# A change to a kernel

A Trainium2 kernel in raw Bass. Each change is traced through the code before it is run; then its result is given, and at the end why.

## The inputs

From the reference program:

~~~python
kernel_name = 'mk_perceiver_d2_seqx_r2_81bd69'
~~~

The reference program's inputs, by name, type and shape:

~~~text
x: float32 [4, 128, 512]
ctx_1024: float32 [4, 2048, 512]
mask_BxS2_bk0: bool [4, 2048]
L0_xattn_Wq: float32 [512, 512]
L0_xattn_bq: float32 [512]
L0_xattn_Wk: float32 [512, 512]
L0_xattn_bk: float32 [512]
L0_xattn_Wv: float32 [512, 512]
L0_xattn_bv: float32 [512]
L0_xattn_Wo: float32 [512, 512]
L0_xattn_bo: float32 [512]
L0_attn_mask: bool [1024, 1024]
L0_attn_Wq: float32 [512, 512]
L0_attn_bq: float32 [512]
L0_attn_Wk: float32 [512, 512]
L0_attn_bk: float32 [512]
L0_attn_Wv: float32 [512, 512]
L0_attn_bv: float32 [512]
L0_attn_Wo: float32 [512, 512]
L0_attn_bo: float32 [512]
L0_ffn_clip_x: float32 [1]
L0_ffn_clip_down: float32 [1]
L0_ffn_w_gate: float32 [1408, 512]
L0_ffn_w_up: float32 [1408, 512]
L0_ffn_w_down: float32 [512, 1408]
L1_xattn_ln_x_g: float32 [512]
L1_xattn_ln_x_b: float32 [512]
L1_xattn_ln_l_g: float32 [512]
L1_xattn_ln_l_b: float32 [512]
L1_xattn_Wq: float32 [512, 1024]
L1_xattn_Wkv: float32 [512, 2048]
L1_xattn_Wout: float32 [1024, 512]
L1_xattn_ln_o_g: float32 [512]
L1_xattn_ln_o_b: float32 [512]
L1_attn_W_qkv: float32 [1536, 512]
L1_attn_b_qkv: float32 [1536]
L1_ffn_w1: float32 [512, 2048]
L1_ffn_b1: float32 [2048]
L1_ffn_w2: float32 [2048, 512]
L1_ffn_b2: float32 [512]
~~~

## The kernel

This version passes the check below. Parts that the changes do not touch are left out, as marked.

~~~python
from contextlib import ExitStack
import concourse.bass as bass
from concourse import mybir
P = 128
B = 4
D = 512
KT = D // P
SKV = 2048
CH = 512
NCH = B * SKV // CH
H = 16
F0 = 1408
# ... lines 13 to 52 left out
def layer_norm(nc, g, name, src, z, zT=None, affine=None, loads=(), clear=None, turns=None, copies=None):
    with ExitStack() as ctx:
# ... lines 55 to 57 left out
        stats_done, moments_done, var_done = m.sem("stats_done"), m.sem("moments_done"), m.sem("var_done")
        std_done, rstd_done, z_done = m.sem("std_done"), m.sem("rstd_done"), m.sem("z_done")
        turned, copied_a, copied_v = m.sem("turned"), m.sem("copied_a"), m.sem("copied_v")
        with nc.Block() as block:
            @block.sync
            def _(sp):
                load(sp, loads)
            if clear is not None:
                @block.gpsimd
                def _(pool):
                    clear(pool)
            @block.vector
            def _(dve):
                for b in range(B):
                    nc.vector.bn_stats(stats[:, b, :], src[:, b, :]).then_inc(stats_done, 1)
                for b in range(B):
                    dve.wait_ge(stats_done, b + 1)
# ... lines 75 to 79 left out
                dve.wait_ge(rstd_done, 1)
                for b in range(B):
                    nc.vector.tensor_scalar(z[:, b, :], src[:, b, :], mv[:, b, 0:1], rstd[:, b:b + 1],
                                            ALU.subtract, ALU.mult).then_inc(z_done, 1)
                if zT is not None:
                    for k in (2, 3):
                        dve.wait_ge(turned, k + 1)
                        if affine is None:
                            nc.vector.tensor_copy(zT[:, k, :], g.PS[:, k, :]).then_inc(copied_v, 1)
                        else:
                            nc.vector.tensor_scalar(zT[:, k, :], g.PS[:, k, :], affine[0][:, k:k + 1],
                                                    affine[1][:, k:k + 1], ALU.mult, ALU.add)\
                                .then_inc(copied_v, 1)
            @block.scalar
            def _(act):
                if copies is not None:
                    copies(act, 0)
                act.wait_ge(var_done, 1)
                nc.scalar.activation(std[:], veps[:], ACT.Sqrt).then_inc(std_done, 1)
                if copies is not None:
                    copies(act, 1)
                if zT is not None:
                    for k in (0, 1):
                        act.wait_ge(turned, k + 1)
                        if affine is None:
                            nc.scalar.copy(zT[:, k, :], g.PS[:, k, :]).then_inc(copied_a, 1)
                        else:
                            nc.scalar.activation(zT[:, k, :], g.PS[:, k, :], ACT.Identity,
                                                 bias=affine[1][:, k:k + 1], scale=affine[0][:, k:k + 1])\
                                .then_inc(copied_a, 1)
            if turns is not None:
                @block.tensor
                def _(pe):
                    turns(pe)
# ... lines 114 to 119 stand in the diff
                            t = nc.tensor.transpose(g.PS[:, k, b * P:(b + 1) * P],
# ... lines 121 to 126 stand in the diff
def transpose_rows(nc, g, name, src, dst, tiles):
    with ExitStack() as ctx:
        m = Memory(nc, ctx, name)
        turned, copied_a, copied_v = m.sem("turned"), m.sem("copied_a"), m.sem("copied_v")
        with nc.Block() as block:
            @block.tensor
            def _(pe):
                for k in range(tiles):
                    for b in range(B):
                        t = nc.tensor.transpose(g.PS[:, k, b * P:(b + 1) * P],
                                                src[:, b, k * P:(k + 1) * P], g.ident[:])
                    t.then_inc(turned, 1)
            @block.scalar
            def _(act):
                for k in range(0, tiles, 2):
                    act.wait_ge(turned, k + 1)
                    nc.scalar.copy(dst[:, k, :], g.PS[:, k, :]).then_inc(copied_a, 1)
            @block.vector
            def _(dve):
                for k in range(1, tiles, 2):
                    dve.wait_ge(turned, k + 1)
                    nc.vector.tensor_copy(dst[:, k, :], g.PS[:, k, :]).then_inc(copied_v, 1)
def add_product(nc, g, name, a, w, bias, loaded, largest=None, shifts=None, wholes=None):
    with ExitStack() as ctx:
        m = Memory(nc, ctx, name)
        aT = m.sb("aT", [P, KT, D])
        turned, copied_a, copied_v = m.sem("turned"), m.sem("copied_a"), m.sem("copied_v")
        product, based, added = m.sem("product"), m.sem("based"), m.sem("added")
        with nc.Block() as block:
            @block.tensor
            def _(pe):
                for k in range(KT):
                    for b in range(B):
# ... lines 160 to 165 stand in the diff
                for b in range(B):
                    for k in range(KT):
                        mm = nc.tensor.matmul(g.PS[:, 4 + b, :], aT[:, k, b * P:(b + 1) * P], w[:, k, :],
                                              start=(k == 0), stop=(k == KT - 1))
                    mm.then_inc(product, 1)
            @block.scalar
            def _(act):
                for k in (0, 2):
                    act.wait_ge(turned, k + 1)
                    nc.scalar.copy(aT[:, k, :], g.PS[:, k, :]).then_inc(copied_a, 1)
                if shifts is not None:
                    shifts(act)
            if wholes is not None:
                @block.gpsimd
                def _(pool):
                    wholes(pool)
            @block.vector
            def _(dve):
                for k in (1, 3):
                    dve.wait_ge(turned, k + 1)
                    nc.vector.tensor_copy(aT[:, k, :], g.PS[:, k, :]).then_inc(copied_v, 1)
                dve.wait_ge(loaded, 32)
                for b in range(B):
                    nc.vector.tensor_tensor(g.x[:, b, :], g.x[:, b, :], bias[:], ALU.add).then_inc(based, 1)
                dve.wait_ge(based, B)
                if largest is not None:
                    largest(dve)
                for b in range(B):
                    dve.wait_ge(product, b + 1)
                    nc.vector.tensor_tensor(g.x[:, b, :], g.PS[:, 4 + b, :], g.x[:, b, :], ALU.add)\
                        .then_inc(added, 1)
def context_attention_0(nc, g, d):
    DH, HG, W = D // H, 4, 33
    UNITS = 8
    S0, J0, O0 = 0, 4, 6
    ROWS = 3 * DH + 2
    COPIES = 3 * HG
    with ExitStack() as ctx:
# ... lines 204 to 513 left out
                        mm.then_inc(outputs, 1)
                    LAG = 3
                    pe.wait_ge(loaded, 48)
                    for f in range(KT):
                        for k in range(KT):
                            mm = nc.tensor.matmul(g.PS[:, f, :], wq[:, k, f * P:(f + 1) * P], zT[:, k, :],
                                                  start=(k == 0), stop=(k == KT - 1))
                        mm.then_inc(product, 1)
                    for n in range(8):
                        pe.wait_ge(w_lo_done, 1 if n < 4 else 2)
                        project(0, n)
                        if n == 2:
                            for f in range(KT):
                                pe.wait_ge(q_done, f + 1)
                                nc.tensor.matmul(g.PS[0:HG, f, :], bkm[:, f, :], qf[:, f, :], start=True, stop=True)\
                                    .then_inc(key_bias, 1)
                    pe.wait_ge(ones_set, 6)
                    for c in range(NCH):
                        for u in range(UNITS):
                            score(c, u)
                            if c + 1 < NCH:
                                project(c + 1, u)
                            if before(c, u, LAG):
                                output(*before(c, u, LAG))
                    for u in range(UNITS - LAG, UNITS):
                        output(NCH - 1, u)
        with ExitStack() as sub:
            s = Memory(nc, sub, "a0o")
            a = s.sb("a", [P, B, D])
            wo, bo, out_loaded = s.sb("wo", [P, KT, D]), s.sb("bo", [P, D]), s.sem("out_loaded")
            rec, bv = s.sb("rec", [P, B, H]), s.sb("bv", [P, D])
            loaded, rec_done, mul_done, a_done = s.sem("loaded"), s.sem("rec_done"), s.sem("mul_done"), s.sem("a_done")
            with nc.Block() as block:
                @block.sync
                def _(sp):
# ... lines 549 to 554 stand in the diff
                    dve.wait_ge(rec_done, 1)
                    for b in range(B):
                        nc.vector.tensor_tensor(a[:, b, :].rearrange("p (h n) -> p h n", h=H), acc[:, b, :, 0:DH],
                                                rec[:, b, :].unsqueeze(2).to_broadcast([P, H, DH]), ALU.mult)\
                            .then_inc(mul_done, 1)
                    dve.wait_ge(loaded, 16)
                    for b in range(B):
                        dve.wait_ge(mul_done, b + 1)
                        nc.vector.tensor_tensor(a[:, b, :], a[:, b, :], bv[:], ALU.add).then_inc(a_done, 1)
            add_product(nc, g, "a0p", a, wo, bo, out_loaded)
def linear_attention_0(nc, g, d, qw):
    DH, HG, W = D // H, 4, 33
    with ExitStack() as ctx:
        m = Memory(nc, ctx, "l0")
        q, k, v = m.sb("q", [P, B, KT, HG * P]), m.sb("k", [P, KT, D]), m.sb("v", [P, B, H, W])
        with ExitStack() as sub:
            s = Memory(nc, sub, "l0q")
            z, zT = q[:, 0, :, :], s.sb("zT", [P, KT, D])
            w = s.sb("w", [P, 2, KT, D])
            bias, bv = s.sb("bias", [P, 2, KT]), s.sb("bv", [P, D])
            ex, pos = [g.next[:, 2 * i:2 * i + 2, :].rearrange("p i n -> p (i n)").bitcast(F32)
                       .rearrange("p (k n) -> p k n", k=2 * KT) for i in range(2)]
            w_in = [s.sem(f"w_in{i}") for i in range(3)]
            product, neg_done, exp_done, pos_done, phi_done = s.sem("product"), s.sem("neg_done"), s.sem("exp_done"), s.sem("pos_done"), s.sem("phi_done")
            cleared, v_done = s.sem("cleared"), s.sem("v_done")
            def weights(i, name):
                return w[:, i % 2, :, :].rearrange("p k n -> p (k n)"), d[name], w_in[i]
            layer_norm(nc, g, "l0ln", g.x, z, zT,
                       loads=[weights(0, "L0a_wqT"), (bias[:, 0, :], d["L0a_bq"], w_in[0]),
                              weights(1, "L0a_wkT"), (bias[:, 1, :], d["L0a_bk"], w_in[1]),
                              (bv[:], d["L0a_bv"].broadcast_to([P, D]), w_in[2])])
            with nc.Block() as block:
                @block.sync
                def _(sp):
                    qw.load(sp, d, "w_gate")
                    sp.wait_ge(product, KT)
                    load(sp, [weights(2, "L0a_wvT")])
                    qw.load(sp, d, "w_up")
                @block.gpsimd
                def _(pool):
                    nc.gpsimd.memset(q[:], 0.0).then_inc(cleared, 1)
                    nc.gpsimd.memset(v[:, :, :, W - 1:W], 1.0).then_inc(cleared, 1)
                    nc.gpsimd.memset(qw.round[:], ROUND).then_inc(qw.round_set, 1)
                @block.tensor
                def _(pe):
                    for i in range(2):
                        pe.wait_ge(w_in[i], 32)
                        for f in range(KT):
                            for t in range(KT):
                                mm = nc.tensor.matmul(g.PS[:, 4 * i + f, :], w[:, i, t, f * P:(f + 1) * P],
                                                      zT[:, t, :], start=(t == 0), stop=(t == KT - 1))
                            mm.then_inc(product, 1)
                    pe.wait_ge(w_in[2], 32)
                    for b in range(B):
                        pe.wait_ge(pos_done, b + 1)
                        for t in range(KT):
                            mm = nc.tensor.matmul(g.PS[:, b, :], zT[:, t, b * P:(b + 1) * P], w[:, 0, t, :],
                                                  start=(t == 0), stop=(t == KT - 1))
                        mm.then_inc(product, 1)
                @block.scalar
                def _(act):
                    for n in range(2 * KT):
                        act.wait_ge(neg_done, n + 1)
                        nc.scalar.activation(ex[:, n, :], ex[:, n, :], ACT.Exp).then_inc(exp_done, 1)
# ... lines 619 to 662 left out
        with ExitStack() as sub:
# ... lines 664 to 667 left out
            outputs, den_done, rec_done, a_done = s.sem("outputs"), s.sem("den_done"), s.sem("rec_done"), s.sem("a_done")
            def out_bank(b, f):
                return 4 + 2 * (b % 2) + f // 2
            with nc.Block() as block:
                @block.sync
                def _(sp):
                    load(sp, [(tri[:], d["tri"], tri_in),
                              (wo[:].rearrange("p k n -> p (k n)"), d["L0a_woT"], out_loaded),
                              (bo[:], d["L0a_bo"].broadcast_to([P, D]), out_loaded)])
                    qw.load(sp, d, "w_down")
                @block.scalar
                def _(act):
                    qw.shift(act, "w_gate")
                    qw.shift(act, "w_up")
                @block.gpsimd
                def _(pool):
                    qw.whole(pool, "w_gate")
                    qw.whole(pool, "w_up")
# ... lines 686 to 710 left out
                def _(dve):
                    def normalise(b):
                        dve.wait_ge(outputs, KT * (b + 1))
                        for half in range(2):
# ... lines 715 to 719 left out
                            nc.vector.reciprocal(rec[:, b, hs], den[:, b, hs]).then_inc(rec_done, 1)
                            dve.wait_ge(rec_done, 2 * b + half + 1)
# ... lines 722 to 744 left out
class QuantisedWeights:
# ... lines 746 to 801 left out
    def turn(self, g, pe, name, i, bank):
        o = self.tiled(self.ints(name), name)
        pe.wait_ge(self.int_done, self.BEFORE[name] + (KT if name == "w_down" else i + 1))
        out = g.PS[:, bank, 0:256].bitcast(BF16)
        for k in range(KT):
            src = o[:, k, i * P:(i + 1) * P] if name == "w_down" else o[:, i, k * P:(k + 1) * P]
            t = self.nc.tensor.transpose(out[:, k * P:(k + 1) * P], src, g.identb[:])
        t.then_inc(self.turned, 1)
    def keep(self, g, act, name, i, bank):
        act.wait_ge(self.turned, FT0 * self.NAMES.index(name) + i + 1)
        out = g.PS[:, bank, 0:256].bitcast(BF16)
# ... lines 813 to 817 left out
def quantised_ffn_0(nc, g, d, qw):
    with ExitStack() as ctx:
# ... lines 820 to 854 left out
        with nc.Block() as block:
            @block.gpsimd
            def _(pool):
                nc.gpsimd.memset(ones[:], 1.0).then_inc(ones_set, 1)
                pool.wait_ge(top_done, 1)
                nc.gpsimd.partition_all_reduce(tops[:, 0:1], top[:, 0:1], P, reduced_max).then_inc(all_done, 1)
                hi, lo = g.next_weights[0]
                pool.wait_ge(diag_done, KT)
                pool.wait_ge(raw_in[0], 16)
                nc.gpsimd.tensor_scalar(raw[:, 0, :], raw[:, 0, :], W_SCALE, 0.0, ALU.mult, ALU.add).then_inc(scaled, 1)
                pool.wait_ge(scaled, 1)
                nc.gpsimd.tensor_scalar(hi[:], raw[:, 0, :], 1.0, 0.0, ALU.mult, ALU.add).then_inc(w_hi_done, 1)
                pool.wait_ge(w_hi_done, 1)
                nc.gpsimd.tensor_tensor(lo[:], raw[:, 0, :], hi[:], ALU.subtract).then_inc(w_lo_done, 1)
                hi, lo = g.next_weights[1]
                pool.wait_ge(wv_hi_done, 4)
                nc.gpsimd.tensor_tensor(lo[:], raw[:, 1, :], hi[:], ALU.subtract).then_inc(w_lo_done, 1)
                pool.wait_ge(top_done, 2)
                nc.gpsimd.partition_all_reduce(tops[:, 1:2], top[:, 1:2], P, reduced_max).then_inc(all_done, 1)
# ... lines 874 to 964 left out
            def _(pe):
# ... lines 966 to 969 left out
                for b in range(B):
                    pe.wait_ge(zq_done, b + 1)
                    for k in range(KT):
                        t = nc.tensor.transpose(g.PS[:, k, 0:256].bitcast(BF16)[:, b * P:(b + 1) * P],
                                                zq[:, b, k * P:(k + 1) * P], g.identb[:])
# ... lines 975 to 1011 left out
def context_attention_1(nc, g, d):
    HF, DH, W = 2, 64, 65
    FT = H // HF
# ... lines 1015 to 1045 left out
    with ExitStack() as ctx:
        m_ = Memory(nc, ctx, "a1")
        q_hi, q_lo = m_.sb("q_hi", [P, B, FT, P], F16), m_.sb("q_lo", [P, B, FT, P], F16)
# ... lines 1049 to 1054 left out
        with ExitStack() as sub:
            s = Memory(nc, sub, "a1q")
            lT, wq, wq_in = s.sb("lT", [P, KT, D]), s.sb("wq", [P, KT, H * DH]), s.sem("wq_in")
            with ExitStack() as sub2:
# ... lines 1059 to 1062 left out
                loaded, made = s2.sem("loaded"), s2.sem("made")
                with nc.Block() as block:
                    @block.sync
                    def _(sp):
                        sp.dma_start(gl[:], d["L1x_gl"]).then_inc(loaded, 16)
                        sp.dma_start(bl[:], d["L1x_bl"]).then_inc(loaded, 16)
                        sp.dma_start(cols[:, 0, :], d["L1x_gx"]).then_inc(loaded, 16)
                        sp.dma_start(cols[:, 1, :], d["L1x_bx"]).then_inc(loaded, 16)
                        sp.dma_start(mask8[:], d["maskcol"]).then_inc(loaded, 16)
                        sp.wait_ge(loaded, 80)
                    @block.vector
                    def _(dve):
                        nc.vector.memset(negones[:], -1.0).then_inc(made, 1)
                        nc.vector.tensor_tensor(ident2[:], g.identb[:, 0:DH], g.identb[:, DH:P], ALU.add)\
                            .then_inc(made, 1)
                        dve.wait_ge(loaded, 80)
                        nc.vector.tensor_scalar(gx[:], cols[:, 0, :], X_SCALE, None, ALU.mult).then_inc(made, 1)
                        nc.vector.tensor_scalar(bx[:], cols[:, 1, :], X_SCALE, None, ALU.mult).then_inc(made, 1)
                        nc.vector.tensor_scalar(maskc[:], mask8[:], -MASKED, MASKED, ALU.mult, ALU.add).then_inc(made, 1)
                layer_norm(nc, g, "a1l1", g.x, z1, loads=[(wq[:].rearrange("p k n -> p (k n)"), d["L1x_wq"], wq_in)])
                layer_norm(nc, g, "a1l2", z1, z2, lT, affine=(gl, bl))
            qf = s.sb("qf", [P, FT, D])
            product, q_done = s.sem("product"), s.sem("q_done")
            hi_done, lo_done, x_hi_done, x_lo_done = (s.sem("hi_done"), s.sem("lo_done"), s.sem("x_hi_done"),
                                                      s.sem("x_lo_done"))
            with nc.Block() as block:
                @block.gpsimd
                def _(pool):
                    nc.gpsimd.tensor_scalar(x_hi[0][:], lT[:], X_SCALE, 0.0, ALU.mult, ALU.add).then_inc(x_hi_done, 1)
                @block.tensor
                def _(pe):
                    pe.wait_ge(wq_in, 16)
                    for f in range(FT):
                        for k in range(KT):
# ... lines 1097 to 1102 stand in the diff
                        act.wait_ge(product, f + 1)
                        nc.scalar.activation(qf[:, f, :], g.PS[:, f, :], ACT.Copy, scale=DH ** -0.5)\
                            .then_inc(q_done, 1)
                        act.wait_ge(q_done, f + 1)
                        nc.scalar.copy(q_hi[:, :, f, :], qf[:, f, :].rearrange("p (b n) -> p b n", b=B))\
                            .then_inc(hi_done, 1)
                @block.vector
                def _(dve):
                    for f in range(FT):
                        dve.wait_ge(hi_done, f + 1)
                        nc.vector.tensor_tensor(q_lo[:, :, f, :], qf[:, f, :].rearrange("p (b n) -> p b n", b=B),
                                                q_hi[:, :, f, :], ALU.subtract).then_inc(lo_done, 1)
                    dve.wait_ge(x_hi_done, 1)
                    nc.vector.scalar_tensor_tensor(out=x_lo[0][:].rearrange("p k n -> p (k n)"),
                                                   in0=lT[:].rearrange("p k n -> p (k n)"), scalar=X_SCALE,
                                                   in1=x_hi[0][:].rearrange("p k n -> p (k n)"), op0=ALU.mult,
                                                   op1=ALU.subtract).then_inc(x_lo_done, 1)
        def mm_keys(out, e, f):
            step = 0
            for i, j in ((0, 0), (0, 1), (1, 0)):
                for k in range(KT):
                    mm = nc.tensor.matmul(out, wk[i][:, k, f * P:(f + 1) * P], (x_hi, x_lo)[j][e][:, k, :],
                                          start=(step == 0), stop=(step == 11))
                    step += 1
            return mm
        def mm_values(out, e, t, group):
            step = 0
            for i, j in ((0, 0), (0, 1), (1, 0)):
                for k in range(KT):
                    mm = nc.tensor.matmul(out, (x_hi, x_lo)[j][e][:, k, t * P:(t + 1) * P],
                                          wv[i][:, k, group * BANK:(group + 1) * BANK],
                                          start=(step == 0), stop=(step == 11))
                    step += 1
            return mm
        with ExitStack() as sub:
# ... lines 1138 to 1143 left out
            k_hi = [s.sb(f"k_hi{i}", [P, FT, CH], F16) for i in range(2)]
            k_lo = [s.sb(f"k_lo{i}", [P, FT, CH], F16) for i in range(2)]
# ... lines 1146 to 1149 left out
            diag = [s.sb(f"diag{i}", [P, FT, 2, DH], BF16) for i in range(2)]
            topb, topx = s.sb("topb", [P, 2, FT], BF16), s.sb("topx", [P, 2, FT], BF16)
            diag0 = [s.sb(f"diag0{b}", [P, FT, 2, DH], BF16) for b in range(B)]
            topb0, topx0 = s.sb("topb0", [P, 2, B, FT], BF16), s.sb("topx0", [P, 2, B, FT], BF16)
# ... lines 1154 to 1166 left out
            stats_done, aggr_done, var_done, ln_done, y0_done = (s.sem(n) for n in (
                "stats_done", "aggr_done", "var_done", "ln_done", "y0_done"))
# ... lines 1169 to 1178 left out
            with nc.Block() as block:
# ... lines 1180 to 1253 left out
                def _(act):
# ... lines 1255 to 1260 left out
                    def evacuate(j, v):
                        e, n = j % 2, v // 2
                        if v % 2 == 0:
                            act.wait_ge(k_product, FT * j + n + 1)
# ... lines 1265 to 1314 left out
                def _(dve):
                    def moments(c, t):
# ... lines 1317 to 1320 left out
                        nc.vector.bn_stats(stats[:, t, :], cf[:, t, :]).then_inc(stats_done, 1)
                        if t < NT - 1:
                            return
                        for t in range(NT):
                            dve.wait_ge(stats_done, NT * c + t + 1)
# ... lines 1326 to 1349 left out
                    def split_lo(j, v):
                        e, n = j % 2, v // 2
                        if v % 2 == 0:
                            dve.wait_ge(k_hi_done, FT * j + n + 1)
# ... lines 1354 to 1364 left out
                    def chunk_top(j, f):
# ... lines 1366 to 1368 left out
                        for h in (2 * f, 2 * f + 1):
                            dve.wait_ge(plain, H * j + h + 1)
                            bank = ring_bank("plain", j, h)
                            if j == 0:
                                nc.vector.tensor_reduce(ctop0[:, :, h], g.PS[:, bank, :].rearrange("p (b n) -> p b n", b=B),
                                                        AX.X, ALU.max).then_inc(ctop_done, 1)
                            else:
                                dve.wait_ge(ctop_done, H * j + h)
                                nc.vector.tensor_tensor_reduce(junk[:], g.PS[:, bank, :], maskr[(j - 1) % 2][:], 1.0,
# ... lines 1378 to 1465 left out
                    for j in range(NJ):
                        for v in range(UNITS):
# ... lines 1468 to 1481 left out
                            if v == 0:
                                after_period(j, FT)
# ... lines 1484 to 1503 left out
                def _(pe):
                    def freed(kind, j, n):
# ... lines 1506 to 1511 left out
                        elif kind == "keys":
                            pe.wait_ge(k_lo_done, FT * j + n + 1)
# ... lines 1514 to 1517 left out
                    def turn(c, k):
                        bank = ring_bank("turn", c, k)
# ... lines 1520 to 1522 left out
                        for t in range(NT):
                            mm = nc.tensor.transpose(g.PS[:, bank, t * P:(t + 1) * P],
                                                     cf[:, t, k * P:(k + 1) * P], g.ident[:])
                        mm.then_inc(turned, 1)
                    def plain_scores(j, f):
                        pe.wait_ge(k_hi_done, FT * j + f + 1)
# ... lines 1529 to 1554 left out
                    def score(j, v):
                        gp, t, e = group_of(v), tile_of(v), j % 2
                        if v % 8 == 0:
                            pe.wait_ge(k_lo_done, FT * j + 4 * gp + 4)
# ... lines 1559 to 1606 left out
                    for j in range(NJ):
                        for v in range(UNITS):
                            if v % 2 == 0:
                                score(j, v)
                                if v == 0:
                                    plain_scores(j, FT - 1)
# ... lines 1613 to 1622 left out
        with ExitStack() as sub:
            s = Memory(nc, sub, "a1o")
            a, aT = s.sb("a", [P, B, H * DH]), s.sb("aT", [P, FT, D])
            rec, rec_done, a_done = s.sb("rec", [P, B, H]), s.sem("rec_done"), s.sem("a_done")
            w, go, bo = s.sb("w", [P, FT, D]), s.sb("go", [P, D]), s.sb("bo", [P, D])
# ... lines 1628 to 1630 left out
            with nc.Block() as block:
                @block.sync
                def _(sp):
                    sp.dma_start(w[:].rearrange("p k n -> p (k n)"), d["L1x_wo"]).then_inc(w_in, 16)
                    sp.dma_start(go[:], d["L1x_go"].broadcast_to([P, D])).then_inc(w_in, 16)
                    sp.dma_start(bo[:], d["L1x_bo"].broadcast_to([P, D])).then_inc(w_in, 16)
                @block.vector
                def _(dve):
                    nc.vector.reciprocal(rec[:], acc[:, :, :, W - 1]).then_inc(rec_done, 1)
                    dve.wait_ge(rec_done, 1)
                    for b in range(B):
                        nc.vector.tensor_tensor(a[:, b, :].rearrange("p (h n) -> p h n", h=H), acc[:, b, :, 0:DH],
                                                rec[:, b, :].unsqueeze(2).to_broadcast([P, H, DH]), ALU.mult)\
                            .then_inc(a_done, 1)
            transpose_rows(nc, g, "a1t", a, aT, FT)
            with nc.Block() as block:
                @block.tensor
                def _(pe):
                    pe.wait_ge(w_in, 48)
                    for b in range(B):
                        for k in range(FT):
                            mm = nc.tensor.matmul(g.PS[:, b, :], aT[:, k, b * P:(b + 1) * P], w[:, k, :],
                                                  start=(k == 0), stop=(k == FT - 1))
                        mm.then_inc(product, 1)
                @block.vector
                def _(dve):
                    dve.wait_ge(w_in, 48)
                    for b in range(B):
                        nc.vector.tensor_tensor(g.x[:, b, :], g.x[:, b, :], bo[:], ALU.add).then_inc(base_done, 1)
                @block.scalar
                def _(act):
                    for b in range(B):
                        act.wait_ge(product, b + 1)
                        nc.scalar.copy(o[:, b, :], g.PS[:, b, :]).then_inc(o_done, 1)
# ... lines 1665 to 1667 left out
                def _(dve):
                    for b in range(B):
                        nc.vector.tensor_tensor(z[:, b, :], z[:, b, :], go[:], ALU.mult).then_inc(mul_done, 1)
                    for b in range(B):
                        dve.wait_ge(mul_done, b + 1)
                        nc.vector.tensor_tensor(g.x[:, b, :], g.x[:, b, :], z[:, b, :], ALU.add).then_inc(x_done, 1)
def self_attention_1(nc, g, d):
    DH, HG, W = D // H, 4, 33
    with ExitStack() as ctx:
        m = Memory(nc, ctx, "s1")
        qT, kd, v = m.sb("qT", [P, KT, D]), m.sb("kd", [P, B, KT, HG * P]), m.sb("v", [P, B, H, W])
        with ExitStack() as sub:
# ... lines 1680 to 1686 left out
            w_in, product, based, prod_done, rot_done = (s.sem(n) for n in (
                "w_in", "product", "based", "prod_done", "rot_done"))
            k_prod_done, k_rot_done, cleared, turned, q_out, k_out, v_done = (s.sem(n) for n in (
                "k_prod_done", "k_rot_done", "cleared", "turned", "q_out", "k_out", "v_done"))
# ... lines 1691 to 1698 left out
                return ap.rearrange("p (h n two) -> p h n two", h=H, two=2)
            def rotate(eng, ops, i, b, parts, turned_done):
                c = cs[:].unsqueeze(1).to_broadcast([P, H, DH // 2])
                n = sn[:].unsqueeze(1).to_broadcast([P, H, DH // 2])
                src, dst = pairs(raw[:, i, b, :]), pairs(rot[:, i, b, :])
                a, t = pairs(ta[:, i, b % 2, :]), pairs(tb[:, i, b % 2, :])
                if b >= 2:
                    eng.wait_ge(turned_done, 2 * (b - 1))
                ops.tensor_tensor(a[:, :, :, 0], src[:, :, :, 0], c, ALU.mult).then_inc(parts, 1)
                ops.tensor_tensor(a[:, :, :, 1], src[:, :, :, 0], n, ALU.mult).then_inc(parts, 1)
                ops.tensor_tensor(t[:, :, :, 0], src[:, :, :, 1], n, ALU.mult).then_inc(parts, 1)
                ops.tensor_tensor(t[:, :, :, 1], src[:, :, :, 1], c, ALU.mult).then_inc(parts, 1)
                eng.wait_ge(parts, 4 * (b + 1))
                ops.tensor_tensor(dst[:, :, :, 0], a[:, :, :, 0], t[:, :, :, 0], ALU.subtract).then_inc(turned_done, 1)
                ops.tensor_tensor(dst[:, :, :, 1], a[:, :, :, 1], t[:, :, :, 1], ALU.add).then_inc(turned_done, 1)
            with nc.Block() as block:
                @block.gpsimd
                def _(pool):
                    nc.gpsimd.memset(kd[:], 0.0).then_inc(cleared, 1)
                    nc.gpsimd.memset(v[:, :, :, W - 1:W], 1.0).then_inc(cleared, 1)
                    for b in range(B):
                        pool.wait_ge(based, 3 * b + 2)
                        if b == 0:
                            pool.wait_ge(b_in, 48)
                        rotate(pool, nc.gpsimd, 1, b, k_prod_done, k_rot_done)
                @block.tensor
                def _(pe):
                    pe.wait_ge(w_in, 48)
                    for b in range(B):
                        for i in range(3):
                            n = 3 * b + i
                            if n >= 6:
                                pe.wait_ge(based, n - 5)
                            for k in range(KT):
# ... lines 1733 to 1738 stand in the diff
                            if n == 0:
                                pe.wait_ge(based, 3 * B)
                                pe.wait_ge(rot_done, 2 * B)
                            if n == KT:
                                pe.wait_ge(k_rot_done, 2 * B)
                            for b in range(B):
# ... lines 1745 to 1750 stand in the diff
                        act.wait_ge(turned, f + 1)
                        nc.scalar.activation(qT[:, f, :], g.PS[:, f, :], ACT.Copy, scale=DH ** -0.5).then_inc(q_out, 1)
                @block.vector
                def _(dve):
                    dve.wait_ge(b_in, 48)
                    dve.wait_ge(cleared, 2)
                    for b in range(B):
                        for i in range(3):
                            dve.wait_ge(product, 3 * b + i + 1)
                            bank, bi = g.PS[:, (3 * b + i) % 6, :], bias[:, i * D:(i + 1) * D]
                            if i < 2:
                                nc.vector.tensor_tensor(raw[:, i, b, :], bank, bi, ALU.add).then_inc(based, 1)
                            else:
                                nc.vector.tensor_tensor(v[:, b, :, 0:DH], bank.rearrange("p (h n) -> p h n", h=H),
                                                        bi.rearrange("p (h n) -> p h n", h=H), ALU.add)\
                                    .then_inc(based, 1)
                        dve.wait_ge(based, 3 * b + 3)
                        rotate(dve, nc.vector, 0, b, prod_done, rot_done)
                    for f in range(KT):
                        dve.wait_ge(turned, KT + f + 1)
                        for h in range(HG):
                            r = slice(h * DH, (h + 1) * DH)
                            nc.vector.tensor_copy(kd[r, :, f, h * P:(h + 1) * P],
                                                  g.PS[r, KT + f, :].rearrange("p (b n) -> p b n", b=B))\
                                .then_inc(k_out, 1)
        with ExitStack() as sub:
            s = Memory(nc, sub, "s1a")
            N = B * KT
            p, pT = s.sb("p", [P, 4, HG * P]), s.sb("pT", [P, 4, HG * P])
            top, rec, y = s.sb("top", [P, N, HG]), s.sb("rec", [P, B, H]), s.sb("y", [P, B, D])
            scores, top_done, less_done, exp_done = (s.sem(n) for n in ("scores", "top_done", "less_done", "exp_done"))
            turned, copied, outputs, rec_done, y_done, x_done = (s.sem(n) for n in (
                "turned", "copied", "outputs", "rec_done", "y_done", "x_done"))
            with nc.Block() as block:
# ... lines 1785 to 1819 left out
                def _(act):
                    for n in range(N + 1):
                        if n < N:
                            act.wait_ge(less_done, n + 1)
                            nc.scalar.activation(p[:, n % 4, :], p[:, n % 4, :], ACT.Exp).then_inc(exp_done, 1)
                        if n >= 1:
                            act.wait_ge(turned, n)
                            if n >= 5:
                                act.wait_ge(outputs, n - 4)
                            nc.scalar.copy(pT[:, (n - 1) % 4, :], g.PS[:, 3 + (n - 1) % 2, :]).then_inc(copied, 1)
                @block.vector
                def _(dve):
                    def normalise(o):
# ... lines 1833 to 1837 left out
                        nc.vector.reciprocal(rec[:, b, hs], out[:, :, W - 1]).then_inc(rec_done, 1)
                        dve.wait_ge(rec_done, o + 1)
# ... lines 1840 to 1845 left out
                    for n in range(N + 5):
                        if n < N:
                            bank = g.PS[:, n % 3, :].rearrange("p (h n) -> p h n", h=HG)
                            dve.wait_ge(scores, n + 1)
                            nc.vector.tensor_reduce(top[:, n, :], bank, AX.X, ALU.max).then_inc(top_done, 1)
# ... lines 1851 to 1853 left out
                            nc.vector.tensor_tensor(p[:, n % 4, :].rearrange("p (h n) -> p h n", h=HG), bank,
# ... lines 1855 to 1858 left out
def fixed_point_ffn_1(nc, g, d, out):
# ... lines 1860 to 1863 left out
    with ExitStack() as ctx:
# ... lines 1865 to 1881 left out
        based, biased, product, u_done, h_done, c_done, k_done, t_done = (m.sem(n) for n in (
            "based", "biased", "product", "u_done", "h_done", "c_done", "k_done", "t_done"))
# ... lines 1884 to 1886 left out
        with nc.Block() as block:
            @block.sync
            def _(sp):
                for b in range(B):
                    sp.wait_ge(x_done, b + 1)
                    sp.dma_start(out[b], g.x[:, b, :]).then_inc(stored, 16)
                sp.wait_ge(stored, 16 * B)
# ... lines 1894 to 1919 left out
            def _(act):
# ... lines 1921 to 1943 left out
                act.wait_ge(based, 3)
# ... lines 1945 to 1952 left out
            def _(pool):
                nc.gpsimd.memset(low[:], -ROUND / 4).then_inc(based, 1)
                nc.gpsimd.memset(high[:], 0.25 - ROUND / 4).then_inc(based, 1)
                nc.gpsimd.memset(knee[:], -1024.0).then_inc(based, 1)
# ... lines 1957 to 2011 left out
def program(nc, d, out):
    SPENT.clear()
    with ExitStack() as ctx:
        g = Globals()
        m = Memory(nc, ctx, "g")
        g.x, g.ident, g.identb = m.sb("x", [P, B, D]), m.sb("ident", [P, P]), m.sb("identb", [P, P], BF16)
        g.PS = ctx.enter_context(nc.psum_tensor("PS", [P, 8, BANK], F32))
        loaded, made = m.sem("loaded"), m.sem("made")
        with nc.Block() as block:
            @block.sync
            def _(sp):
                sp.dma_start(g.x[:], d["x"].rearrange("b p n -> p b n")).then_inc(loaded, 16)
                sp.dma_start(g.ident[:], d["ident"]).then_inc(loaded, 16)
                sp.wait_ge(loaded, 32)
            @block.vector
            def _(dve):
                dve.wait_ge(loaded, 32)
                nc.vector.tensor_copy(g.identb[:], g.ident[:]).then_inc(made, 1)
                dve.wait_ge(made, 1)
# ... lines 2031 to 2113 left out
~~~

## The check

Each version is built for the chip and then run in the instruction-level simulator with its race detector on. The run must end, and the outputs must be finite and agree with the reference within bounds. A version can fail by a data race, a semaphore race, a deadlock, NaN or inf, wrong values, a read of memory that it has not written, or a refusal by the build. The simulator fills memory that was never written with NaN and refuses most reads of bytes that still belong to an earlier tile. The race detector takes semaphore waits and drains, with what follows from them, as order. Queue order serves between TensorE's matmuls and transposes, except in the row-tile case below; on another engine it does not order a compute instruction's write after an earlier compute instruction's read, whatever the distance. It also counts as data races, when nothing orders them, two engines on one PSUM bank and 32-partition quadrant, reads included; two matmuls from different row tiles of one tiling mode into one bank and quadrant; and two Pool instructions in which different Q7 cores both read or both write the same 16 partitions, the cores being counted from each operand's start partition. A wait on an engine's compute instruction covers its earlier compute instructions. Most reads of SBUF or PSUM bytes last written under another tensor's name are refused, padding included.

## Change 1, to the kernel above

~~~diff
--- before.py
+++ after.py
@@ -114,6 +114,8 @@
             if zT is not None:
                 @block.tensor
                 def _(pe):
+                    pe.wait_ge(stats_done, 1)
+                    idle_matmuls(nc, g, 32)
                     for b in range(B):
                         pe.wait_ge(z_done, b + 1)
                         for k in range(KT):
@@ -121,6 +123,10 @@
                                                     z[:, b, k * P:(k + 1) * P], g.ident[:])
                             if b == B - 1:
                                 t.then_inc(turned, 1)
+                        idle_matmuls(nc, g, 3 if b < B - 1 else 24)
+def idle_matmuls(nc, g, n):
+    for _ in range(n):
+        nc.tensor.matmul(g.PS[:, 7, 0:P], g.identb[:], g.identb[:], start=True, stop=True)
 def load(sp, loads):
     for dst, src, sem in loads:
         sp.dma_start(dst, src).then_inc(sem, 16)
@@ -160,6 +166,7 @@
                         t = nc.tensor.transpose(g.PS[:, k, b * P:(b + 1) * P], a[:, b, k * P:(k + 1) * P],
                                                 g.ident[:])
                     t.then_inc(turned, 1)
+                    idle_matmuls(nc, g, 3 if k < KT - 1 else 12)
                 pe.wait_ge(loaded, 32)
                 pe.wait_ge(copied_a, 2)
                 pe.wait_ge(copied_v, 2)
@@ -549,6 +556,10 @@
                     load(sp, [(bv[:], d["L0x_bv"].broadcast_to([P, D]), loaded),
                               (wo[:].rearrange("p k n -> p (k n)"), d["L0x_woT"], out_loaded),
                               (bo[:], d["L0x_bo"].broadcast_to([P, D]), out_loaded)])
+                @block.tensor
+                def _(pe):
+                    pe.wait_ge(rec_done, 1)
+                    idle_matmuls(nc, g, 60)
                 @block.vector
                 def _(dve):
                     nc.vector.reciprocal(rec[:], acc[:, :, :, W - 1]).then_inc(rec_done, 1)
@@ -1097,6 +1108,8 @@
                             mm = nc.tensor.matmul(g.PS[:, f, :], wq[:, k, f * P:(f + 1) * P], lT[:, k, :],
                                                   start=(k == 0), stop=(k == KT - 1))
                         mm.then_inc(product, 1)
+                    pe.wait_ge(hi_done, FT)
+                    idle_matmuls(nc, g, 40)
                 @block.scalar
                 def _(act):
                     for f in range(FT):
@@ -1733,6 +1746,9 @@
                                 mm = nc.tensor.matmul(g.PS[:, n % 6, :], zT[:, k, b * P:(b + 1) * P],
                                                       w[:, k, i * D:(i + 1) * D], start=(k == 0), stop=(k == KT - 1))
                             mm.then_inc(product, 1)
+                    pe.wait_ge(based, 2 * B)
+                    for n in range(10):
+                        nc.tensor.matmul(g.PS[:, 6, :], g.identb[:], w[:, 0, 0:D // 2].bitcast(BF16), start=True, stop=True)
                     for i in range(2):
                         for f in range(KT):
                             n = KT * i + f
@@ -1745,6 +1761,9 @@
                                 t = nc.tensor.transpose(g.PS[:, n, b * P:(b + 1) * P], rot[:, i, b, f * P:(f + 1) * P],
                                                         g.ident[:])
                             t.then_inc(turned, 1)
+                    pe.wait_ge(q_out, KT)
+                    for n in range(30):
+                        nc.tensor.matmul(g.PS[:, 0, :], g.identb[:], w[:, 0, 0:D // 2].bitcast(BF16), start=True, stop=True)
                 @block.scalar
                 def _(act):
                     for f in range(KT):
~~~

### Trace

1. The diff, hunk by hunk.
- `layer_norm`, tensor block: adds `pe.wait_ge(stats_done, 1)`, 32 idle matmuls first, then 3 or 24 after each `b`. They write bank 7, columns 0:128.
- New helper `idle_matmuls`: `g.PS[:, 7, 0:P]` from `g.identb` twice, `start=True, stop=True`.
- `add_product`: 3 or 12 idle matmuls after each `k` of transposes, bank 7.
- `context_attention_0`, last block: a new tensor queue, `pe.wait_ge(rec_done, 1)`, 60 idle matmuls, bank 7.
- `context_attention_1`, query block: `pe.wait_ge(hi_done, FT)`, 40 idle matmuls, bank 7.
- `self_attention_1`: after the projections, `pe.wait_ge(based, 2 * B)` and 10 matmuls into bank 6 with `w[:, 0, 0:D // 2].bitcast(BF16)` as moving operand.
- `self_attention_1`: after the transposes, `pe.wait_ge(q_out, KT)` and 30 such matmuls into bank 0.

2. Helper operands. `g.identb` is [128, 128] BF16, written by `nc.vector.tensor_copy(g.identb[:], g.ident[:])` in the first block, followed by `dve.wait_ge(made, 1)`. Both operands are finite zeros and ones. The output is 128 fp32 columns, 512 bytes, inside one 2 KiB bank, from TensorE to PSUM. `idle_matmuls` is a module name resolved at call time, so its position after `layer_norm` does no harm.

3. `layer_norm` semaphores. `stats_done` is raised four times, only by `bn_stats` on the vector queue, from 0 to 4. is followed by this: the PE wait at 1 can be met only by that queue, and nothing in this block clears it. The vector queue does not wait on the PE before `z_done`, so no cycle forms: vector reaches `z_done` through `var_done`, scalar's `std_done` and its own `rstd_done`.

4. `layer_norm` banks. Transposes fill banks 0 to 3; scalar reads banks 0 and 1, vector 2 and 3, after `turned`. Does anybody else touch bank 7 while the idle matmuls run? With `zT` set, the printed vector and scalar lines name only `k` in 0..3. `copies` and `turns` are bodies not shown; a caller giving both `turns` and `zT` would define two tensor queues, so these belong to another case as far as the printed lines tell. The trailing 24 matmuls after b = 3 end the block; the next block reads `zT` with no wait on `copied_a`, so the block boundary already has to order engines. In `linear_attention_0` bank 7 is next written by the PE itself, at i = 1, f = 3, and read after `product`.

5. Accumulation bits. A `start=True` matmul clears bank 7's bits on all four quadrants. Is any group open in bank 7 then? In `layer_norm` none. In `add_product`, the product group for b = 3 uses bank 4 + 3 = 7, but it starts after all `k` trips and the waits on `copied_a` and `copied_v`, with its own `start=(k == 0)`. The Trainium skill's PSUM page says first_mm clears the bits and overwrites, so the product overwrites the identity remains. Vector reads bank 7 only at `dve.wait_ge(product, 4)`, an increment placed on a later matmul of the same queue. This closes.

6. `add_product` transposes: `t.then_inc(turned, 1)` keeps its place for k = 0..3, giving 1..4; the idle matmuls carry no increment. Scalar and vector read banks 0..3, disjoint from 7.

7. `context_attention_0`, last block. `rec_done` goes 0 to 1 by the reciprocal. Vector then works on `a`, `acc`, `rec` and `bv`, all SBUF. The 60 matmuls have bank 7 to themselves, and the following `add_product` begins in a new block. No fault.

8. `context_attention_1`. FT = 16 / 2 = 8, so f = 7 puts a real product in bank 7. Does the idle matmul overtake its reader? Scalar runs the activation from `g.PS[:, 7, :]` (`q_done` = 8), waits for `q_done` 8, copies, raises `hi_done` to 8. The PE waits for `hi_done` 8, so the bank 7 read is complete. Vector there reads only SBUF. Closed by `pe.wait_ge(hi_done, FT)`.

9. `self_attention_1`, order of the first insertion. Projections use `n % 6`, banks 0 to 5; bank 6 is unread until n = 6 of the transposes. `based` reaches 8 on the vector queue after products through n = 7; all 12 products are already issued, so no deadlock. Then transposes with n = KT·i + f = 6 rewrite bank 6 for b = 0..3, all 512 columns, on the same queue. Vector reads bank 6 after `turned` 7. Ordered.

10. Second insertion. `q_out` reaches 4 after scalar's reads of banks 0..3, which depend on `turned` 1..4. The PE writes bank 0 while vector may read banks 4..7: disjoint. No race, and `q_out` has one incrementing queue.

11. The moving operand. The projection slices `w[:, k, i * D:(i + 1) * D]` against `zT`; the definition is left out, but 256 elements bitcast to fill a 512-column bank mean four-byte elements, fp32. `pe.wait_ge(w_in, 48)` precedes, so the bytes are written and the name is the same. What values do they hold as BF16? Each fp32 weight yields its high half, a sane BF16, and its low half, arbitrary mantissa bits. A low half whose bits 14 to 7 are all ones is inf or NaN, about 1 in 256. There are 128 × 256 = 32768 low halves, so about 128 such values unless the weights are rounded to BF16, which no printed line does.

12. What follows. `lhsT.T @ rhs` with the identity: a column holding one inf or NaN gives 0 · inf = NaN on the other 127 partitions. Bank 6 thus receives NaN in about 100 columns, ten times, and bank 0 thirty times. Bank 6 is overwritten before its reader, and bank 0 is not read again in this block, so final outputs need not be touched. Still, NaN arises inside the run, and the check counts NaN or inf as a failure in its own right, with NaN also serving as its mark for unwritten memory.

13. Weighing. Ordering closes everywhere; the closest place was bank 7 in the query block, closed by `hi_done`. The remaining fault is the bitcast weights, whose low halves make NaN in PSUM on every schedule. Whether the check acts on a value later overwritten is the only doubt. Forecast: non-finite values appear at the first bank 6 matmuls of `self_attention_1`.

Verdict before the run: it produces NaN or inf (chance of passing: 37 in 100).

### Result

The version produced NaN or inf.

~~~text
NonfiniteError: s1q_w has 117 nan elements, 0.17852783203125%
~~~

## Trying a fix

Steps 11 and 12 found it. `s1q_w` is the bitcast slice of `w`: 117 of 128 × 512 = 65536 BF16 elements are 0.1785 percent. Both inserted loops need a finite operand; `g.identb`, already used by `idle_matmuls`, is one, and no other added matmul bitcasts.

~~~diff
--- before.py
+++ after.py
@@ -1748,6 +1748,6 @@
                             mm.then_inc(product, 1)
                     pe.wait_ge(based, 2 * B)
-                    for n in range(10):
-                        nc.tensor.matmul(g.PS[:, 6, :], g.identb[:], w[:, 0, 0:D // 2].bitcast(BF16), start=True, stop=True)
+                    for n in range(40):
+                        nc.tensor.matmul(g.PS[:, 6, 0:P], g.identb[:], g.identb[:], start=True, stop=True)
                     for i in range(2):
                         for f in range(KT):
@@ -1763,6 +1763,6 @@
                             t.then_inc(turned, 1)
                     pe.wait_ge(q_out, KT)
-                    for n in range(30):
-                        nc.tensor.matmul(g.PS[:, 0, :], g.identb[:], w[:, 0, 0:D // 2].bitcast(BF16), start=True, stop=True)
+                    for n in range(120):
+                        nc.tensor.matmul(g.PS[:, 0, 0:P], g.identb[:], g.identb[:], start=True, stop=True)
                 @block.scalar
                 def _(act):
~~~

Zeros and ones cannot produce NaN, and the banks and waits stay as they were: bank 6 is rewritten by the transposes on the same queue, and bank 0 has been read once `q_out` is 4. Four times as many matmuls of 128 columns keep the streamed column total. No semaphore count or memory total changes. The remaining risk is a race or a later fault that the stop at `s1q_w` hid, for instance in left-out users of bank 7. Chance of passing: 88 in 100.

The patched version passed the check.

The run bears out the cause and shows no second fault; it tested both loops together, not on a chip. The patch cures the fault for the check and adds no wait. The streamed columns stay at 5120 and 15360. It gives up the 512-column matmuls on weight data: 160 matmuls of 128 columns on the identity replace 40. Giving the fp32 slice of `w` to `g.ident` would be another mend at the same lines, not tried.

## Why change 1 failed

The rule is the check's own: the outputs have to be finite, and a NaN in a float operand that a matmul reads fails the run as well, even where the result is scrap. Before the change, the printed PE lines of this block read `w` only at its own four-byte width, in the projections, so no low half stood as a number of its own.

The code points to no harm in a chip's output. Bank 6 is rewritten by the n = 6 transposes before vector reads it, and bank 0 is not read again in this block. The next block's scores writes are left out. Not run.

On a chip. Only the checker objects to this; by the code and the pages no harm to the result on a chip follows (not run).

The trace in hindsight. Step 11 decided it, and the count in the message also bears out the four-byte elements of `w`, whose definition is left out.

Step 12 places the NaN in banks 6 and 0, but the message names the operand, so likely the read itself was refused. That settles the doubt in step 13: the check acts although the result in bank 6 would later be overwritten. Step 4 rested on bodies of `copies` and `turns` not shown, and step 2 on the contents of `ident`; the patched version keeps both accesses and passes.

To carry over. When filler matmuls borrow a live buffer through a `bitcast` to a narrower float, work out which bit patterns the low halves can hold; this check rejects NaN even where the result is scrap that is later overwritten.
